# A change to a kernel

A Trainium2 kernel in Tile. Each change is traced through the code before it is run; then its result is given, and at the end why.

## The inputs

From the reference program:

~~~python
kernel_name = 'mk_seq_preln_d1_jaxref_r8_09df77'
_drawn_inputs = setup_inputs
def setup_inputs(seed: int=0):
    np.random.seed(seed)
    _w = jnp.asarray
    def _L0_attn_setup():
        import jax, jax.numpy as jnp
        import numpy as np
        HIDDEN = 512
        HEADS = 32
        D_K = HIDDEN // HEADS
        key = jax.random.key(seed)
        ks = jax.random.split(key, 5)
        scale = 1.0 / np.sqrt(HIDDEN)
        x = jax.random.normal(ks[0], (2, 256, HIDDEN), dtype=jnp.float32)
        w_q = jax.random.uniform(ks[1], (HIDDEN, HIDDEN), jnp.float32, -scale, scale)
        w_k = jax.random.uniform(ks[2], (HIDDEN, HIDDEN), jnp.float32, -scale, scale)
        w_v = jax.random.uniform(ks[3], (HIDDEN, HIDDEN), jnp.float32, -scale, scale)
        w_o = jax.random.uniform(ks[4], (HIDDEN, HIDDEN), jnp.float32, -scale, scale)
        return {'x': x, 'w_q': w_q, 'w_k': w_k, 'w_v': w_v, 'w_o': w_o}
    _L0_attn_in = _L0_attn_setup()
    def _L0_ffn_setup():
        import jax, jax.numpy as jnp
        import numpy as np
        import math
        SQRT7 = math.sqrt(7.0)
        EPS = 1e-05
        def int4_quant(x):
            beta = jnp.mean(jnp.abs(x), axis=-1, keepdims=True)
            x_q = jnp.clip(jnp.round(x * SQRT7 / (beta + EPS)), -8, 7)
            return x_q * (beta * SQRT7) / SQRT7
        def int8_quant(x):
            gamma = jnp.max(jnp.abs(x), axis=-1, keepdims=True)
            x_q = jnp.clip(jnp.round(x * 127.0 / (gamma + EPS)), -128, 127)
            return x_q * gamma / 127.0
        def bitlinear(x, w, scale):
            w_mean = jnp.mean(jnp.abs(w))
            w_q = jnp.clip(jnp.round(w / (w_mean + EPS)), -1.0, 1.0)
            w_eff = w_q * w_mean * scale
            return jnp.einsum('...i,oi->...o', x, w_eff)
        key = jax.random.key(seed)
        ks = jax.random.split(key, 4)
        H, I = (512, 1376)
        B, S = (2, 256)
        x = jax.random.normal(ks[0], (B, S, H), dtype=jnp.float32)
        w_gate = jax.random.uniform(ks[1], (I, H), jnp.float32, -1.0, 1.0) / np.sqrt(H)
        w_up = jax.random.uniform(ks[2], (I, H), jnp.float32, -1.0, 1.0) / np.sqrt(H)
        w_down = jax.random.uniform(ks[3], (H, I), jnp.float32, -1.0, 1.0) / np.sqrt(I)
        ones = jnp.ones((1,), jnp.float32)
        return {'x': x, 'w_gate': w_gate, 'w_up': w_up, 'w_down': w_down, 's_gate': ones, 's_up': ones, 's_down': ones}
    _L0_ffn_in = _L0_ffn_setup()
    _d = {'L0_attn_x': _L0_attn_in['x'], 'L0_attn_w_q': _L0_attn_in['w_q'], 'L0_attn_w_k': _L0_attn_in['w_k'], 'L0_attn_w_v': _L0_attn_in['w_v'], 'L0_attn_w_o': _L0_attn_in['w_o'], 'L0_ffn_w_gate': _L0_ffn_in['w_gate'], 'L0_ffn_w_up': _L0_ffn_in['w_up'], 'L0_ffn_w_down': _L0_ffn_in['w_down'], 'L0_ffn_s_gate': _L0_ffn_in['s_gate'], 'L0_ffn_s_up': _L0_ffn_in['s_up'], 'L0_ffn_s_down': _L0_ffn_in['s_down']}
    _x0 = _d['L0_attn_x']
    _d['L0_attn_x'] = jax.random.normal(jax.random.fold_in(jax.random.key(seed), 1), (2, 1024, 512), dtype=_x0.dtype)
    del _x0
    return _d
def setup_inputs(seed=0):
    import zlib
    import numpy as np
    out = dict(_drawn_inputs(seed))
    spreads = {}
    factors = {}
    for name, (base, spread) in spreads.items():
        noise = np.random.default_rng([zlib.crc32(name.encode()), seed]).standard_normal(out[name].shape)
        drawn = base * np.exp(spread * noise) if base else spread * noise
        out[name] = jnp.asarray(drawn.astype(out[name].dtype))
    for name, factor in factors.items():
        out[name] = (out[name] * factor).astype(out[name].dtype)
    return out
~~~

## The kernel

This version passes the check below. Parts that the changes do not touch are left out, as marked.

~~~python
import math
from collections import deque
from contextlib import ExitStack
import concourse.bass as bass
import concourse.tile as tile
from concourse import mybir
from concourse._compat import with_exitstack
from concourse.masks import make_identity
F32 = mybir.dt.float32
F32R = mybir.dt.float32r
BF16 = mybir.dt.bfloat16
FP8 = mybir.dt.float8e4
I32 = mybir.dt.int32
AF = mybir.ActivationFunctionType
ALU = mybir.AluOpType
AX = mybir.AxisListType
PSUM = bass.MemoryType.PSUM
DRAM = bass.MemoryType.DRAM
P = 128
SQRT7 = math.sqrt(7.0)
EPS = 1e-5
MAGIC = 1.5 * 2.0**23
RSQRT_SEED = 0x5F3759DF
SWAP16 = list(range(16, 32)) + list(range(16))
class Fillers:
    URGENT = 16
    WIDTH = {"proj": 4, "norm": 2, "ffn": 10, "back": 99}
    def __init__(self):
        self.now = self.slot = 0
        self.tasks = {kind: [] for kind in self.WIDTH}
        self.done = set()
        self.scores = 0
        self.held = []
        self.kind = "o"
    def add(self, name, gen, after=(), kind="proj", due=1e9):
        self.tasks[kind].append(
            {
                "name": name, "gen": gen, "after": set(after), "wake": 0, "take": False, "kind": "",
                "short": False, "due": due, "list": kind, "begun": False,
            }
        )
        self.tasks[kind].sort(key=lambda t: t["due"])
    def _bank(self):
        self.held = [x for x in self.held if x[1] is None or x[1] > self.now]
        kinds = [k for k, _ in self.held]
        if "o" not in kinds:
            return "o"
        return "s" if kinds.count("s") < self.scores else ""
    def _ready(self, task):
        if task["wake"] > self.now or not task["after"] <= self.done:
            return False
        return not task["take"] or self._bank()
    def _step(self, task):
        task["begun"] = True
        if task["take"]:
# ... lines 56 to 76 left out
    def _candidates(self):
        proj, norm, ffn = (self.tasks[k][: self.WIDTH[k]] for k in ("proj", "norm", "ffn"))
        urgent = [t for t in proj if t["due"] - self.slot < self.URGENT]
        return urgent + norm + ffn + proj[len(urgent) :]
    def urgent(self):
        return any(t["due"] - self.slot < self.URGENT for t in self.tasks["proj"])
    def left(self):
        return any(self.tasks.values())
    def _back(self):
        for task in list(self.tasks["back"]):
            if self._ready(task):
                self._step(task)
        for kind in ("proj", "norm"):
            for task in self.tasks[kind][: self.WIDTH[kind]]:
                if not task["begun"] and self._ready(task):
                    self._step(task)
    def run(self, budget, short=False):
        self._back()
        while budget > 0:
            task = next((t for t in self._candidates() if self._ready(t) and t["short"] >= short), None)
            if task is None:
                break
            budget -= self._step(task)
        self.now += 1
        return budget
    def turn(self):
        self._back()
        for task in self._candidates():
            while task in self.tasks[task["list"]] and self._ready(task):
                if self._step(task):
                    break
        self.now += 1
    def ensure(self, *names):
        start = self.now
        while not set(names) <= self.done:
            self.run(1e9)
            assert self.now - start < 400, names
@with_exitstack
# ... lines 115 to 129 left out
):
    nc = tc.nc
    ctx.enter_context(tc.manual_schedule())
    B, S, H = x.shape
    I = wgT.shape[1]
    NT = S // P
    KC = H // P
    NG = H // P
    QB = 512
    NQ = S // QB
    TQ = QB // P
    FC = (I + P - 1) // P
    SCALE = 0.25
    LEAD = 2
    const = ctx.enter_context(tc.tile_pool(name="const", bufs=1))
    sb = ctx.enter_context(tc.tile_pool(name="sb", bufs=1))
    sp = ctx.enter_context(tc.tile_pool(name="sp", bufs=3))
    dram = ctx.enter_context(tc.tile_pool(name="dram", bufs=1, space=DRAM))
    ps_s = ctx.enter_context(tc.tile_pool(name="ps_s", bufs=3, space=PSUM))
    ps_a = ctx.enter_context(tc.tile_pool(name="ps_a", bufs=1, space=PSUM))
    ps_o = ctx.enter_context(tc.tile_pool(name="ps_o", bufs=1, space=PSUM))
    fill = Fillers()
    eye = sb.tile([P, 512], F32, tag="tmp", name="eye", bufs=3)[:, :P]
    make_identity(nc, eye)
    identb = const.tile([P, P], BF16, name="identb")
    nc.vector.tensor_copy(identb, eye)
    identr = const.tile([P, P], F32R, name="identr")
    nc.vector.tensor_copy(identr, eye)
    ident = identr.bitcast(F32)
    onesr = const.tile([P, P], F32R, name="onesr")
# ... lines 160 to 162 left out
    lowrow = const.tile([P, 1], F32, name="lowrow")
# ... lines 164 to 166 left out
    second = const.tile([P, 1], I32, name="second")
# ... lines 168 to 170 left out
    negmagic = const.tile([P, 1], F32, name="negmagic")
    nc.vector.memset(negmagic, -MAGIC)
    mcols = [const.tile([P, TQ, P], F32R, name=f"mcols{k}") for k in range(2)]
    vst = [const.tile([P, 2, 4, 4, 32], F32, name=f"vst{k}") for k in range(1)]
# ... lines 175 to 180 left out
    wscale = [const.tile([P, 1], F32, name=f"wscale{m}") for m in range(3)]
    wg = const.tile([P, KC, I], FP8, name="wg")
    wu = const.tile([P, KC, I], FP8, name="wu")
    wd = const.tile([P, FC, H], FP8, name="wd")
    def wide(name):
        return sb.tile([P, 512], F32, tag="wide", name=name, bufs=2)
    def scores_psum(name):
        return ps_s.tile([P, 2, QB], F32, tag="s", name=name)
    def spare(name, dtype=F32, cols=512):
        if fill.kind == "s":
            return ps_s.tile([P, 2 * cols], dtype, tag="s", name=name)[:, :cols]
        return ps_o.tile([P, cols], dtype, tag="o", name=name)
    def inverse_root(dst, var, k, name):
        a = sp.tile([P, k], F32, tag="ra", name=f"ra_{name}")
        t = sp.tile([P, k], F32, tag="rt", name=f"rt_{name}")
        y = sp.tile([P, k], F32, tag="ry", name=f"ry_{name}")
        nc.vector.tensor_scalar(a, var, EPS, None, ALU.add)
        nc.vector.tensor_scalar(
            t.bitcast(I32), a.bitcast(I32), 1, None, ALU.logical_shift_right
        )
        nc.vector.tensor_scalar(
            y.bitcast(I32), t.bitcast(I32), -1, RSQRT_SEED, ALU.mult, ALU.add
        )
        for i in range(3):
            nc.vector.tensor_tensor(t, y, y, ALU.mult)
            nc.vector.scalar_tensor_tensor(t, t, -0.5, a, ALU.mult, ALU.mult)
            nc.vector.scalar_tensor_tensor(dst if i == 2 else y, t, 1.5, y, ALU.add, ALU.mult)
    xnT = {}
    def norm_inputs(b, half, fast, need=()):
        tiles = range(4 * half, 4 * half + 4)
        xs = {}
        for t in tiles:
            xs[t] = sb.tile([P, H], F32, tag="x", name=f"x_{b}_{t}", bufs=4)
            nc.sync.dma_start(xs[t], x[b, t * P : (t + 1) * P, :])
        yield ("gap", 4)
        mv = sp.tile([P, 4, 2], F32, tag="mv1", name=f"mv1_{b}_{half}")
        for i, t in enumerate(tiles):
            st = sp.tile([P, 6], F32, tag="bn", name=f"bn1_{b}_{t}")
# ... lines 219 to 221 left out
        r = sp.tile([P, 4], F32, tag="rstd1", name=f"rstd1_{b}_{half}")
# ... lines 223 to 225 left out
        xnT[b, half] = sb.tile([P, KC, QB], F32, tag=f"xnT{half}", name=f"xnT{b}_{half}")
# ... lines 227 to 241 left out
    qD = {
        (b, g, h): dram.tile([2, 8 * 32, QB], F32, name=f"qD_{b}_{g}_{h}")
# ... lines 244 to 247 left out
    kD = {(b, g): dram.tile([8 * 32, S], F32, name=f"kD_{b}_{g}") for b in range(B) for g in range(NG)}
    vD = {
        (b, g, s): dram.tile([P, NT, P], F32, name=f"vD_{b}_{g}_{s}")
# ... lines 251 to 254 left out
    wt = {}
    def done(names):
        while not set(names) <= fill.done:
            yield ("gap", 1)
    def proj_weights(ap, g, name):
        w = sb.tile([P, KC, P], F32, tag="w", name=name, bufs=4)
        nc.sync.dma_start(
            w, ap.rearrange("(c p) e -> p c e", p=P)[:, :, g * P : (g + 1) * P]
        )
        return w
    def project_qk(b, g, which, h, have):
# ... lines 266 to 275 left out
        ps = spare(f"ps{name}")
# ... lines 277 to 282 left out
        hi = sb.tile([P, QB], F32R, tag="hi", name=f"hi_{name}", bufs=2)
        lo = sb.tile([P, QB], F32R, tag="lo", name=f"lo_{name}", bufs=2)
        full = sb.tile([P, QB], F32, tag="full", name=f"full_{name}", bufs=1)
# ... lines 286 to 291 left out
        for l, part in enumerate((hi, lo)):
# ... lines 293 to 300 left out
    def doubled(w, s, name):
        d = sb.tile([P, 2, QB], F32, tag="e", name=name, bufs=4)[:, 0, :]
        d = d.rearrange("p (c r a d) -> p c r a d", c=KC, r=4, a=2)
        src = w.rearrange("p c (r s d) -> p c r s d", s=2, d=16)[:, :, :, s, :]
        for a in range(2):
            nc.gpsimd.tensor_copy(d[:, :, :, a, :], src)
        return d.rearrange("p c r a d -> p c (r a d)")
    def first_qk(n, which, h, w):
        b, hq, g, s = steps[n]
        name = f"{'qk'[which]}1_{n}_{h}"
        ps = spare(f"ps{name}")
# ... lines 312 to 315 left out
        if which == 0:
            qst[n] = [sb.tile([P, QB], F32R, tag="qst", name=f"qst_{n}_{l}", bufs=6) for l in range(2)]
# ... lines 318 to 320 left out
        if h == 0:
            kst[n] = sb.tile([P, S], F32R, tag="kst", name=f"kst_{n}", bufs=3)
        hi = sb.tile([P, QB], F32R, tag="hi", name=f"hi_{name}", bufs=2)
# ... lines 324 to 327 left out
    def step_k(n):
        b, _, g, s = steps[n]
        return kD[b, g].rearrange("(r s e) q -> s r e q", r=4, s=2)[s]
    def project_v(b, g, half, have):
        w = proj_weights(wvT, g, f"wv_{b}_{g}_{half}")
        yield ("gap", 4)
        yield from done(have)
        yield ("take",)
        ps = spare(f"psv_{b}_{g}_{half}")
# ... lines 337 to 358 left out
    steps = [
        (b, h, g, s) for b in range(B) for h in range(NQ) for g in range(NG) for s in range(2)
    ]
    kst, qst, vt = {}, {}, {}
    pm, mrow, probs = {}, {}, {}
    def load_k(n):
        kst[n] = sb.tile([P, S], F32R, tag="kst", name=f"kst_{n}", bufs=3)
        nc.sync.dma_start(kst[n].bitcast(F32), step_k(n))
    def load_q(n):
        b, h, g, s = steps[n]
        qst[n] = []
        for l in range(2):
            q = sb.tile([P, QB], F32R, tag="qst", name=f"qst_{n}_{l}", bufs=6)
            rows = qD[b, g, h][l].rearrange("(r s e) q -> s r e q", r=4, s=2)[s]
            nc.sync.dma_start(q.bitcast(F32), rows)
            qst[n].append(q)
    def load_v(n):
        b, h, g, s = steps[n]
        vt[n] = sb.tile([P, NT, 4, 32], F32, tag="v", name=f"v_{n}", bufs=2)
        nc.sync.dma_start(vt[n].rearrange("p t r e -> p (t r e)"), vD[b, g, s].rearrange("p t e -> p (t e)"))
    def max_tile(n, i, j):
        if i == 0 and n not in pm:
            pm[n] = sp.tile([P, TQ, 2, 4], F32, tag="pm", name=f"pm_{n}")
        return scores_psum(f"psm_{n}_{i}_{j}")
    def max_mm(n, i, j, ps, l):
        kh, t = divmod(i, TQ)
        for r in (2 * j, 2 * j + 1):
            rows = slice(32 * r, 32 * r + 32)
            nc.tensor.matmul(
                ps[:, r % 2, :],
                qst[n][l][rows, t * P : (t + 1) * P],
                kst[n][rows, kh * QB : (kh + 1) * QB],
                start=(l == 0),
                stop=(l == 1),
            )
    def max_reduce(n, i, j, ps):
        kh, t = divmod(i, TQ)
        nc.vector.tensor_reduce(pm[n][:, t, kh, 2 * j : 2 * j + 2], ps, AX.X, ALU.max, negate=True)
    def max_parts(n):
        m = sp.tile([P, TQ, 4], F32, tag="m", name=f"m_{n}")
        p = pm.pop(n)
        nc.vector.tensor_tensor(m, p[:, :, 0, :], p[:, :, 1, :], ALU.min)
        cols = mcols[n % 2].rearrange("p t (r c) -> p t r c", r=4)
        nc.vector.tensor_copy(cols[:, :, :, 0], m)
        nc.vector.tensor_tensor(cols[:, :, :, 1], m, cols[:, :, :, 0].bitcast(F32), ALU.subtract)
    def max_rows(n):
        ps = scores_psum(f"psn_{n}")[:, 0, :]
        for t in range(TQ):
            nc.tensor.matmul(
                ps[:, t * P : (t + 1) * P], mcols[n % 2][:, t, :], identr, start=True, stop=True
            )
        mrow[n] = sb.tile([P, QB], F32R, tag="mrow", name=f"mrow_{n}", bufs=2)
        nc.scalar.copy(mrow[n], ps)
    probs = {}
    def exp_mm(n, i, j, ps, l):
        for r in (2 * j, 2 * j + 1):
            rows = slice(32 * r, 32 * r + 32)
            if l < 2:
                left, right = kst[n][rows, i * P : (i + 1) * P], qst[n][l][rows, :]
            else:
                rows = slice(32 * r, 32 * r + 2)
                left, right = onesr[rows, :], mrow[n][rows, :]
            nc.tensor.matmul(ps[:, r % 2, :], left, right, start=(l == 0), stop=(l == 2))
    def exponentials(n, i, j, ps):
        e = sb.tile([P, 2, QB], F32, tag="e", name=f"e_{n}_{i}_{j}", bufs=4)
        nc.scalar.activation(e, ps, AF.Exp, scale=SCALE)
        probs.setdefault((n, i), {})[j] = e
    def scores(exps, maxs):
        es = [(*x, scores_psum(f"pse_{x[0]}_{x[1]}_{x[2]}")) for x in exps]
        ms = [(*x, max_tile(*x)) for x in maxs]
# ... lines 429 to 438 left out
    acc, po, OT = {}, {}, {}
    def weigh_values(n, i):
        if i == 0:
            acc[n] = ps_a.tile([P, QB], F32, tag="a", name=f"pso_{n}")
# ... lines 443 to 451 left out
        if i == NT - 1:
            po[n] = sb.tile([P, QB], F32, tag="po", name=f"po_{n}", bufs=3)
            nc.scalar.copy(po[n], acc[n])
    def normalise(n):
        b, h, g, _ = steps[n]
        p0, p1 = po.pop(n - 1), po.pop(n)
        dD = dram.tile([4, 2, QB], F32, name=f"dD_{n}")
        rD = dram.tile([4, 2, QB], F32, name=f"rD_{n}")
        yield ("gap", 3)
        for s, p in enumerate((p0, p1)):
            nc.sync.dma_start(dD[:, s, :], p[16 * (1 - s) :: 32, :])
        yield ("gap", 3)
        k = 8 * QB // P
        den = sp.tile([P, k], F32, tag="den", name=f"den_{n}", bufs=2)
        nc.sync.dma_start(den, bass.AP(dD.tensor, dD.offset, [[k, P], [1, k]]))
        yield ("gap", 4)
        nc.vector.copy_predicated(p0, second.to_broadcast([P, QB]), p1)
        nc.vector.reciprocal(den, den)
        yield ("gap", 2)
        nc.sync.dma_start(bass.AP(rD.tensor, rD.offset, [[k, P], [1, k]]), den)
        yield ("gap", 3)
        rden = sb.tile([P, QB], F32, tag="rden", name=f"rden_{n}", bufs=1)
        nc.sync.dma_start(
            rden, bass.AP(rD.tensor, rD.offset, [[QB, 8], [0, 16], [1, QB]])
        )
        yield ("gap", 4)
        OT[b, h, g] = sb.tile([P, QB], F32, tag="OT", name=f"OT_{b}_{h}_{g}", bufs=5)
        nc.gpsimd.tensor_tensor(OT[b, h, g], p0, rden, ALU.mult)
    def normalise_last(n):
        b, h, g, _ = steps[n]
        p0, p1 = po.pop(n - 1), po.pop(n)
        den = sb.tile([P, QB], F32, tag="rden", name=f"den_{n}", bufs=1)
        nc.scalar.copy(den, acc.pop(n))
        ot = sb.tile([P, QB], F32, tag="OT", name=f"OT_{b}_{h}_{g}", bufs=5)
        for i in range(TQ):
            cols = slice(i * P, (i + 1) * P)
            nc.vector.copy_predicated(den[:, cols], second.to_broadcast([P, P]), p0[:, cols])
            nc.vector.copy_predicated(p0[:, cols], second.to_broadcast([P, P]), p1[:, cols])
            nc.vector.stream_shuffle(den[:, cols], den[:, cols], SWAP16)
            nc.vector.reciprocal(den[:, cols], den[:, cols])
            nc.vector.tensor_tensor(ot[:, cols], p0[:, cols], den[:, cols], ALU.mult)
        OT[b, h, g] = ot
    wo = []
    def load_wo():
        for g in range(NG):
            t = const.tile([P, H], F32, name=f"wo{g}")
            nc.sync.dma_start(t, woT[g * P : (g + 1) * P, :])
            wo.append(t)
        yield ("gap", 1)
    mats = (
        [
            (ap, [(c, n, P, min(512, I - n)) for c in range(KC) for n in range(0, I, 512)])
            for ap in (wgT, wuT)
        ]
        + [(wdT, [(c, 0, min(P, I - c * P), H) for c in range(FC)])]
    )
    wsum, whalf = {}, {}
    def load_raw(m, i, name):
        ap, parts = mats[m]
        c, n, rows, cols = parts[i]
        t = sb.tile([P, 512], F32, tag="raw", name=f"{name}{m}_{c}_{n}", bufs=4)
        nc.gpsimd.dma_start(t[:rows, :cols], ap[c * P : c * P + rows, n : n + cols])
        return t
    def weight_sums():
        for m in range(3):
            wsum[m] = const.tile([P, 12], F32, name=f"wsum{m}")
            nc.gpsimd.memset(wsum[m], 0.0)
        todo = [(m, i) for m in range(3) for i in range(len(mats[m][1]))]
        raw = deque()
        for k in range(len(todo) + 3):
            if k < len(todo):
                raw.append(load_raw(*todo[k], "raw"))
            if k >= 3:
                m, i = todo[k - 3]
                c, n, rows, cols = mats[m][1][i]
                junk = sb.tile([P, 512], BF16, tag="junk", name=f"junk{m}_{i}", bufs=1)
# ... lines 528 to 534 left out
    def weight_means():
        tot = sp.tile([P, 3], F32, tag="wtot", name="wtot")
# ... lines 537 to 539 left out
        ps = spare("pswm")
        nc.tensor.matmul(ps[:, 0:3], ones, tot, start=True, stop=True)
        mean = sp.tile([P, 3], F32, tag="wmean", name="wmean")
# ... lines 543 to 547 left out
        h = const.tile([P, 3, 2], F32, name="whalf")
# ... lines 549 to 551 left out
    def weight_quant(m):
        h = whalf[0]
        parts = mats[m][1]
        raw = deque(load_raw(m, i, "raws") for i in range(2))
        yield ("gap", 2)
        for i, (c, n, rows, cols) in enumerate(parts):
# ... lines 558 to 560 left out
            low = sb.tile([P, 512], BF16, tag="low", name=f"low{m}_{i}", bufs=2)[:rows, :cols]
# ... lines 562 to 568 left out
    x2, stat = {}, {}
    def until(*what):
        while any(order >= 0 and f"{stage}_{order}" not in fill.done for stage, order in what):
            yield ("gap", 1)
    def output_proj(b, h, tiles):
        k = f"{b}_{h}_{tiles[0]}"
        w = len(tiles)
        xr = {}
        def residual(i):
            t = h * TQ + i
            xr[i] = wide(f"xr_{b}_{t}")
            nc.sync.dma_start(xr[i], x[b, t * P : (t + 1) * P, :])
        residual(tiles[0])
        mv = sp.tile([P, TQ, 2], F32, tag="mv2", name=f"mv2_{k}", bufs=3)[:, :w, :]
        for j, i in enumerate(tiles):
            if j + 1 < w:
                residual(tiles[j + 1])
            yield ("take",)
            ps = spare(f"psy_{b}_{h}_{i}")
            for g in range(NG):
                while (b, h, g) not in OT:
                    yield ("gap", 1)
                nc.tensor.matmul(
                    ps,
                    OT[b, h, g][:, i * P : (i + 1) * P],
                    wo[g],
                    start=(g == 0),
                    stop=(g == NG - 1),
                )
                if g < NG - 1:
                    yield ("pe", 860.0)
            yield from until(("ffn", (b * NQ + h) * TQ + i - 6))
            x2[b, h, i] = sb.tile([P, H], F32, tag="x2", name=f"x2_{b}_{h}_{i}", bufs=6)
            nc.vector.tensor_tensor(x2[b, h, i], ps, xr.pop(i), ALU.add)
            yield ("give",)
            yield ("pe", 860.0)
            st = sp.tile([P, 6], F32, tag="bn", name=f"bn2_{b}_{h}_{i}")
            nc.vector.bn_stats(st, x2[b, h, i])
            nc.vector.bn_aggr(mv[:, j, :], st)
        r, neg, dev, beta, a, c3, cg = (
            sp.tile([P, TQ], F32, tag=tag, name=f"{tag}_{k}", bufs=3)[:, :w]
            for tag in ("rstd2", "neg", "dev", "beta", "a4", "c3", "cg")
        )
        inverse_root(r, mv[:, :, 1], w, f"2_{k}")
        nc.vector.tensor_scalar(neg, mv[:, :, 0], -1.0, None, ALU.mult)
        yield ("gap", 1)
        for j, i in enumerate(tiles):
            junk = sb.tile([P, 512], BF16, tag="junk", name=f"junkx_{b}_{h}_{i}", bufs=1)
            nc.scalar.activation(
                junk, x2[b, h, i], AF.Abs, bias=neg[:, j : j + 1], accum_out=dev[:, j : j + 1]
            )
        yield ("gap", 1)
        nc.vector.scalar_tensor_tensor(beta, dev, 1.0 / H, r, ALU.mult, ALU.mult)
        nc.vector.tensor_scalar(a, beta, EPS, None, ALU.add)
        nc.vector.reciprocal(a, a)
        nc.vector.scalar_tensor_tensor(a, a, SQRT7, r, ALU.mult, ALU.mult)
        nc.vector.tensor_scalar(cg, beta, wscale[0], None, ALU.mult)
        nc.vector.tensor_tensor(cg, cg, cg, ALU.mult)
        nc.vector.scalar_tensor_tensor(c3, beta, wscale[1], cg, ALU.mult, ALU.mult)
        for j, i in enumerate(tiles):
            stat[b, h, i] = (mv[:, j, 0:1], a[:, j : j + 1], c3[:, j : j + 1])
    chunks = [(n, min(512, I - n)) for n in range(0, I, 512)]
    xqT, inter, iq = {}, {}, {}
    def ffn_input(b, h, i, last):
        k = f"{b}_{h}_{i}"
        order = (b * NQ + h) * TQ + i
        yield from until(("input", order - 1), ("product", order - 2))
        mean, a, _ = stat[b, h, i]
        xt = x2[b, h, i]
        xn = sb.tile([P, H], F32, tag="tmp", name=f"xn2_{k}", bufs=3)
# ... lines 639 to 644 left out
        xq = sb.tile([P, H], BF16, tag="xq", name=f"xq_{k}", bufs=1)
# ... lines 646 to 649 left out
        ps = spare(f"psxq_{k}", BF16, 1024)
        for c in range(KC):
            nc.tensor.transpose(ps[:, c * P : (c + 1) * P], xq[:, c * P : (c + 1) * P], identb)
        xqT[order] = sb.tile([P, KC, P], BF16, tag="xqT", name=f"xqT_{k}", bufs=2)
# ... lines 654 to 657 left out
    chunks = [(n, min(512, I - n)) for n in range(0, I, 512)]
    def ffn_product(b, h, i, last):
        k = f"{b}_{h}_{i}"
        order = (b * NQ + h) * TQ + i
        yield from until(("input", order), ("product", order - 1), ("quant", order - 2))
        xT = xqT.pop(order)
        inter[order] = sb.tile([P, I], F32, tag="inter", name=f"inter_{k}", bufs=2)
        g2 = {}
        def product(name, w, n, size):
            ps = spare(name)[:, :size]
            for c in range(KC):
                nc.tensor.matmul(
                    ps, xT[:, c, :], w[:, c, n : n + size], start=(c == 0), stop=(c == KC - 1)
                )
            return ps
        def gate(j):
            n, size = chunks[j]
            yield ("take",)
            ps = product(f"pg_{k}_{n}", wg, n, size)
            g2[j] = sb.tile([P, 512], F32, tag="g2", name=f"g2_{k}_{n}", bufs=2)[:, :size]
            nc.scalar.activation(g2[j], ps, AF.Relu)
            if last:
                nc.scalar.activation(g2[j], g2[j], AF.Square)
            else:
                nc.gpsimd.tensor_tensor(g2[j], g2[j], g2[j], ALU.mult)
            yield ("give",)
            yield ("pe", 900.0)
        def up(j):
            n, size = chunks[j]
            yield ("take",)
            ps = product(f"pu_{k}_{n}", wu, n, size)
            nc.vector.tensor_tensor(inter[order][:, n : n + size], ps, g2.pop(j), ALU.mult)
            yield ("give",)
            yield ("pe", 900.0)
        for f, j in ((gate, 0), (gate, 1), (up, 0), (gate, 2), (up, 1), (up, 2)):
            yield from f(j)
    def ffn_output(b, h, i, last):
        k = f"{b}_{h}_{i}"
        t = h * TQ + i
        order = (b * NQ + h) * TQ + i
        yield from until(("product", order))
        c3 = stat[b, h, i][2]
        v = inter.pop(order)
        gm, d, f, cd = (
            sp.tile([P, 1], F32, tag=s, name=f"{s}_{k}", bufs=4) for s in ("gm", "d8", "f8", "cd")
        )
        nc.vector.tensor_reduce(gm, v, AX.X, ALU.max, apply_absolute_value=True)
# ... lines 705 to 713 left out
        iq = sb.tile([P, I], BF16, tag="iq", name=f"iq_{k}", bufs=2)
        nc.scalar.activation(iq, v, AF.Identity, bias=negmagic)
# ... lines 716 to 718 left out
        iqT = sb.tile([P, FC, P], BF16, tag="iqT", name=f"iqT_{k}", bufs=1)
        for first, end in ((0, 8), (8, FC)):
# ... lines 721 to 736 left out
        yield ("gap", 1)
        yield ("take",)
        py = spare(f"py_{k}")
        for c in range(FC):
            rows = min(P, I - c * P)
            nc.tensor.matmul(
                py, iqT[:rows, c, :], wd[:rows, c, :], start=(c == 0), stop=(c == FC - 1)
            )
            if c in (3, 7):
                yield ("pe", 900.0)
        fill.done.add(f"down_{order}")
        y = sb.tile([P, H], F32, tag="tmp", name=f"y_{k}", bufs=3)
        nc.vector.scalar_tensor_tensor(y, py, cd, x2.pop((b, h, i)), ALU.mult, ALU.add)
        yield ("give",)
        yield ("pe", 700.0)
        yield ("gap", 2)
        nc.sync.dma_start(out[b, t * P : (t + 1) * P, :], y)
    def now(gen):
        for _ in gen:
            pass
    firsts = [norm_inputs(0, half, True) for half in range(2)]
    next(firsts[0])
    wk1 = proj_weights(wkT, 0, "wk1")
    wq1 = proj_weights(wqT, 0, "wq1")
    for k, ap in enumerate((s_gate, s_up, s_down)):
        t = const.tile([P, 1], F32, name=f"scale{k}")
        nc.sync.dma_start(t, ap.partition_broadcast(P))
        s_sb.append(t)
    early = [project_v(0, 0, half, ["ln_0_1"]) for half in range(2)]
    for gen in early:
        next(gen)
    next(firsts[1])
    w2 = {(s, k): doubled(w, s, f"w{'qk'[k]}2_{s}") for s in range(2) for k, w in ((1, wk1), (0, wq1))}
    for _ in range(5):
        next(firsts[0])
    fill.kind = "s"
    now(firsts[0])
    for _ in range(5):
# ... lines 775 to 777 left out
    fill.kind = "o"
    def first(n, *which):
        for k, h in which:
            yield ("take",)
            first_qk(n, k, h, w2[n, k])
            yield ("give",)
            yield ("pe", 3440.0)
    def keep_keys():
        yield ("gap", 2)
        for n in range(2):
            nc.sync.dma_start(step_k(n), kst[n].bitcast(F32))
    def due_k(n):
        return NT * n - 5
    def due_v(n):
        return NT * n + 8
# ... lines 793 to 799 left out
    for half in range(2):
# ... lines 801 to 803 left out
    for b in range(B):
# ... lines 805 to 814 left out
        for g in range(NG):
            n = first_step[b, 0, g]
            if b or g:
                fill.add(f"k_{b}_{g}_0", project_qk(b, g, 1, 0, have[:1]), due=due_k(n))
                fill.add(f"k_{b}_{g}_1", project_qk(b, g, 1, 1, have), [f"k_{b}_{g}_0"], due=due_k(n))
                fill.add(f"q_{b}_{g}_0", project_qk(b, g, 0, 0, have[:1]), due=due_k(n))
                for half in range(2):
                    fill.add(f"v_{b}_{g}_{half}", project_v(b, g, half, [have[half]]), due=due_v(n))
            fill.add(f"q_{b}_{g}_1", project_qk(b, g, 0, 1, have), due=due_k(first_step[b, 1, g]))
    LE = NT + LEAD
    NSTEP = len(steps)
    fill.add("sums", weight_sums(), ["first_1"], "back")
    fill.add("wo", load_wo(), ["sums"], "back")
    fill.add("means", weight_means(), ["sums"], "back")
    for m in range(3):
        fill.add(f"quant{m}", weight_quant(m), [f"quant{m - 1}"] if m else ["means"], "back")
    ffns = deque()
    for b in range(B):
        for h in range(NQ):
            last = b == B - 1 and h == NQ - 1
            ready = [f"norm_{b}_{h}_{g}" for g in range(NG - last)] + ["wo"]
            for tiles in ((0, 1), (2, 3)) if b == B - 1 else (tuple(range(TQ)),):
                name = f"out_{b}_{h}_{tiles[0]}"
                ffns.append((name, output_proj(b, h, tiles), ready, 0))
                for i in tiles:
                    order = (b * NQ + h) * TQ + i
                    quants = [f"quant{m}" for m in range(3)]
                    for stage, gen in (("input", ffn_input), ("product", ffn_product), ("ffn", ffn_output)):
                        after = [name] if stage == "input" else quants
                        due = 3 * order + {"input": 5, "product": 3, "ffn": 1}[stage]
                        ffns.append((f"{stage}_{order}", gen(b, h, i, last), after, due))
    def feed():
        while ffns and set(ffns[0][2]) <= fill.done | {ffns[0][2][0]}:
            name, gen, after, due = ffns.popleft()
            fill.add(name, gen, after, "ffn", due)
    SHARE, MORE = 1300.0, 1800.0
    left = 0.0
    for T in range(LE + NT * NSTEP + 1):
        fill.slot = T
        ne, ie = divmod(T - LE, NT)
        nm, im = divmod(T, NT)
        nw, iw = divmod(T - LE - 1, NT)
        fill.scores = int(T < LE - 1 or T >= NT * NSTEP)
# ... lines 858 to 863 left out
        if (T - 8) % NT == 0 and 0 <= (T - 8) // NT < NSTEP:
# ... lines 865 to 867 left out
            load_v(n)
        if T in (TQ, NT):
            fill.ensure(f"first_{T // NT}")
        if im == 0 and 0 < nm <= NSTEP:
            max_parts(nm - 1)
        exps = [(ne, ie, j) for j in range(2)] if 0 <= ne < NSTEP else []
        maxs = [(nm, im, j) for j in (1, 0)] if nm < NSTEP else []
        mixed = bool(exps and maxs)
        if mixed:
            scores(exps[:1], maxs[:1])
        elif exps:
            scores(exps, [])
        if 0 <= nw < NSTEP:
            weigh_values(nw, iw)
            if iw == NT - 1 and nw % 2 and nw < NSTEP - 1:
                b, h, g, _ = steps[nw]
                fill.add(f"norm_{b}_{h}_{g}", normalise(nw), (), "back")
        feed()
        fill.run(100.0, short=True)
        if mixed:
            scores(exps[1:], maxs[1:])
        elif maxs:
            scores([], maxs)
        if im == 1 and 0 < nm <= NSTEP:
            max_rows(nm - 1)
        share = MORE if fill.urgent() else SHARE
        left = fill.run(min(share + left, share))
    fill.scores = 3
    normalise_last(NSTEP - 1)
    while ffns or fill.left():
        feed()
        fill.turn()
def kernel(
    L0_attn_x,
    L0_attn_w_q,
    L0_attn_w_k,
    L0_attn_w_v,
    L0_attn_w_o,
    L0_ffn_w_gate,
    L0_ffn_w_up,
    L0_ffn_w_down,
    L0_ffn_s_gate,
    L0_ffn_s_up,
    L0_ffn_s_down,
):
    import numpy as np
    import concourse.bacc as bacc
    from concourse.bass_utils import run_bass_kernel_spmd
    given = {
        "x": L0_attn_x,
        "wqT": np.asarray(L0_attn_w_q).T,
        "wkT": np.asarray(L0_attn_w_k).T,
        "wvT": np.asarray(L0_attn_w_v).T,
        "woT": np.asarray(L0_attn_w_o).T,
        "wgT": np.asarray(L0_ffn_w_gate).T,
        "wuT": np.asarray(L0_ffn_w_up).T,
        "wdT": np.asarray(L0_ffn_w_down).T,
        "s_gate": L0_ffn_s_gate,
        "s_up": L0_ffn_s_up,
        "s_down": L0_ffn_s_down,
    }
    nc = bacc.Bacc("TRN2", target_bir_lowering=False, num_devices=1)
    arrays, args = {}, []
    for name, a in given.items():
        a = np.ascontiguousarray(a)
        arrays[f"in_{name}"] = a
        args.append(
            nc.dram_tensor(f"in_{name}", a.shape, mybir.dt.from_np(a.dtype), kind="ExternalInput").ap()
        )
    shape = arrays["in_x"].shape
    args.append(nc.dram_tensor("out", shape, F32, kind="ExternalOutput").ap())
    with tile.TileContext(nc) as tc:
        kernel_body(tc, *args)
    r = run_bass_kernel_spmd(nc, [arrays], core_ids=[0])
    return r.results[0]["out"]
~~~

## The check

Each version is built for the chip and then run in the instruction-level simulator with its race detector on. The run must end, and the outputs must be finite and agree with the reference within bounds. A version can fail by a data race, a semaphore race, a deadlock, NaN or inf, wrong values, a read of memory that it has not written, or a refusal by the build. The simulator fills memory that was never written with NaN and refuses most reads of bytes that still belong to an earlier tile. Tile gives a tile its slot at its first write; tiles of one tag take their slots in the order in which the code first writes them, while other ready work may be reordered; a deadlock over slots is found when the kernel is built. The race detector takes semaphore waits and drains, with what follows from them, as order. Queue order serves between TensorE's matmuls and transposes, except in the row-tile case below; on another engine it does not order a compute instruction's write after an earlier compute instruction's read, whatever the distance. It also counts as data races, when nothing orders them, two engines on one PSUM bank and 32-partition quadrant, reads included; two matmuls from different row tiles of one tiling mode into one bank and quadrant; and two Pool instructions in which different Q7 cores both read or both write the same 16 partitions, the cores being counted from each operand's start partition. A wait on an engine's compute instruction covers its earlier compute instructions. Most reads of SBUF or PSUM bytes last written under another tensor's name are refused, padding included.

## Change 1, to the kernel above

~~~diff
--- before.py
+++ after.py
@@ -111,6 +111,53 @@
         while not set(names) <= self.done:
             self.run(1e9)
             assert self.now - start < 400, names
+class Line:
+    AHEAD = 0.4
+    LAG = {"PE": 0.3, "ACT": 0.15, "DVE": 0.1, "POOL": 0.15}
+    def __init__(self, banks):
+        self.banks = banks
+        self.open = [0.0] * len(banks)
+        self.engine = dict.fromkeys(self.LAG, 0.0)
+        self.events = {}
+        self.tasks = []
+    def add(self, gen, order):
+        self.tasks.append({"gen": gen, "order": order, "ready": 0.0, "want": next(gen), "bank": None})
+    def _start(self, task):
+        engine, _, what = task["want"]
+        after = what.get("after", ())
+        if not all(e in self.events for e in after):
+            return None
+        start = max([task["ready"], self.engine[engine]] + [self.events[e] for e in after])
+        if what.get("bank"):
+            start = max(start, min(self.open))
+        return start
+    def run(self):
+        while self.tasks:
+            found = None
+            for task in self.tasks:
+                start = self._start(task)
+                if start is None:
+                    continue
+                key = start + self.AHEAD * task["order"]
+                if found is None or key < found[0]:
+                    found = (key, start, task)
+            _, start, task = found
+            engine, us, what = task["want"]
+            if what.get("bank"):
+                k = self.open.index(min(self.open))
+                self.open[k] = 1e9
+                task["bank"] = k
+            self.bank = self.banks[task["bank"]] if task["bank"] is not None else None
+            self.engine[engine] = start + us
+            task["ready"] = start + us + self.LAG[engine]
+            if what.get("done"):
+                self.events[what["done"]] = task["ready"]
+            if what.get("free"):
+                self.open[task["bank"]] = task["ready"]
+            try:
+                task["want"] = next(task["gen"])
+            except StopIteration:
+                self.tasks.remove(task)
 @with_exitstack
 def kernel_body(
     ctx: ExitStack,
@@ -477,20 +524,29 @@
         yield ("gap", 4)
         OT[b, h, g] = sb.tile([P, QB], F32, tag="OT", name=f"OT_{b}_{h}_{g}", bufs=5)
         nc.gpsimd.tensor_tensor(OT[b, h, g], p0, rden, ALU.mult)
-    def normalise_last(n):
-        b, h, g, _ = steps[n]
-        p0, p1 = po.pop(n - 1), po.pop(n)
-        den = sb.tile([P, QB], F32, tag="rden", name=f"den_{n}", bufs=1)
-        nc.scalar.copy(den, acc.pop(n))
-        ot = sb.tile([P, QB], F32, tag="OT", name=f"OT_{b}_{h}_{g}", bufs=5)
-        for i in range(TQ):
-            cols = slice(i * P, (i + 1) * P)
-            nc.vector.copy_predicated(den[:, cols], second.to_broadcast([P, P]), p0[:, cols])
-            nc.vector.copy_predicated(p0[:, cols], second.to_broadcast([P, P]), p1[:, cols])
-            nc.vector.stream_shuffle(den[:, cols], den[:, cols], SWAP16)
-            nc.vector.reciprocal(den[:, cols], den[:, cols])
-            nc.vector.tensor_tensor(ot[:, cols], p0[:, cols], den[:, cols], ALU.mult)
-        OT[b, h, g] = ot
+    tokens = {}
+    def divide(ps, s, tiles):
+        ps = ps.rearrange("p (t r e) -> p t r e", r=4, e=32)
+        n = ps.shape[1]
+        r = sp.tile([P, TQ, 4, 1], F32, tag="den", name=f"rtok_{s}_{tiles.start}", bufs=2)[:, :n]
+        nc.vector.reciprocal(r, ps[:, :, :, 16 * (1 - s) : 16 * (1 - s) + 1])
+        nc.vector.tensor_tensor(
+            tokens[0].rearrange("p t (r e) -> p t r e", r=4)[:, tiles, :, 16 * s : 16 * s + 16],
+            ps[:, :, :, 16 * s : 16 * s + 16],
+            r.to_broadcast([P, n, 4, 16]),
+            ALU.mult,
+        )
+    def first_tokens(n):
+        tokens[0] = sb.tile([P, TQ, P], F32, tag="full", name="tokens", bufs=1)
+        p = po.pop(n)
+        yield ("gap", 2)
+        yield ("take",)
+        ps = spare(f"pst_{n}")
+        for t in range(TQ):
+            nc.tensor.transpose(ps[:, t * P : (t + 1) * P], p[:, t * P : (t + 1) * P], ident)
+        divide(ps, 0, slice(0, TQ))
+        yield ("give",)
+        yield ("pe", 900.0)
     wo = []
     def load_wo():
         for g in range(NG):
@@ -751,6 +807,215 @@
         yield ("pe", 700.0)
         yield ("gap", 2)
         nc.sync.dma_start(out[b, t * P : (t + 1) * P, :], y)
+    def partial_output(b, h):
+        xr = {}
+        def residual(i):
+            t = h * TQ + i
+            xr[i] = wide(f"xr_{b}_{t}")
+            nc.sync.dma_start(xr[i], x[b, t * P : (t + 1) * P, :])
+        residual(0)
+        for i in range(TQ):
+            if i + 1 < TQ:
+                residual(i + 1)
+            yield ("take",)
+            ps = spare(f"psy_{b}_{h}_{i}")
+            for g in range(NG - 1):
+                nc.tensor.matmul(
+                    ps, OT[b, h, g][:, i * P : (i + 1) * P], wo[g], start=(g == 0), stop=(g == NG - 2)
+                )
+                if g < NG - 2:
+                    yield ("pe", 860.0)
+            yield from until(("ffn", (b * NQ + h) * TQ + i - 6))
+            x2[b, h, i] = sb.tile([P, H], F32, tag="x2", name=f"x2_{b}_{h}_{i}", bufs=6)
+            nc.vector.tensor_tensor(x2[b, h, i], ps, xr.pop(i), ALU.add)
+            yield ("give",)
+            yield ("pe", 860.0)
+    def the_end(n):
+        b, h, g, _ = steps[n]
+        twos = [scores_psum(f"end_{k}") for k in range(3)]
+        banks = [two[:, j, :] for two in twos for j in range(2)]
+        banks.append(ps_o.tile([P, 512], F32, tag="o", name="end_o"))
+        banks.append(ps_a.tile([P, 512], F32, tag="a", name="end_a"))
+        line = Line(banks)
+        p1 = po.pop(n)
+        ot = sb.tile([P, QB], F32, tag="OT", name=f"OT_{b}_{h}_{g}", bufs=5)
+        stats = sp.tile([P, TQ, 2], F32, tag="mv2", name="mv2_end", bufs=3)
+        names = ("rstd2", "neg", "dev", "beta", "a4", "c3", "cg")
+        r, neg, dev, beta, a, c3, cg = (
+            sp.tile([P, TQ], F32, tag=tag, name=f"{tag}_end", bufs=3) for tag in names
+        )
+        def values(k):
+            tiles = slice(2 * k, 2 * k + 2)
+            cols = [slice(t * P, (t + 1) * P) for t in (2 * k, 2 * k + 1)]
+            yield "PE", 0.6, {"bank": True}
+            ps = line.bank[:, : 2 * P]
+            for j in range(2):
+                nc.tensor.transpose(ps[:, j * P : (j + 1) * P], p1[:, cols[j]], ident)
+            yield "DVE", 0.6, {"free": True}
+            divide(ps, 1, tiles)
+            yield "PE", 0.6, {"bank": True}
+            ps = line.bank[:, : 2 * P]
+            for j in range(2):
+                nc.tensor.transpose(ps[:, j * P : (j + 1) * P], tokens[0][:, 2 * k + j, :], ident)
+            yield "ACT", 0.4, {"free": True, "done": f"ot{k}"}
+            nc.scalar.copy(ot[:, 2 * k * P : 2 * (k + 1) * P], ps)
+        def output(i):
+            yield "PE", 1.8, {"bank": True, "after": (f"ot{i // 2}",)}
+            ps = line.bank
+            xt = x2[b, h, i]
+            nc.tensor.matmul(ps, ident, xt, start=True, stop=False)
+            nc.tensor.matmul(ps, ot[:, i * P : (i + 1) * P], wo[g], start=False, stop=True)
+            yield "ACT", 0.6, {}
+            nc.scalar.copy(xt, ps)
+            yield "DVE", 0.9, {"free": True, "done": f"moments{i}"}
+            st = sp.tile([P, 6], F32, tag="bn", name=f"bn2_end_{i}")
+            nc.vector.bn_stats(st, ps)
+            nc.vector.bn_aggr(stats[:, i, :], st)
+        def scales(k):
+            c = slice(2 * k, 2 * k + 2)
+            yield "DVE", 0.2, {"after": tuple(f"moments{i}" for i in (2 * k, 2 * k + 1)), "done": f"neg{k}"}
+            nc.vector.tensor_scalar(neg[:, c], stats[:, c, 0], -1.0, None, ALU.mult)
+            yield "DVE", 2.5, {"done": f"rstd{k}"}
+            inverse_root(r[:, c], stats[:, c, 1], 2, f"2_end_{k}")
+            yield "DVE", 1.3, {"after": (f"dev{2 * k}", f"dev{2 * k + 1}"), "done": f"scale{k}"}
+            nc.vector.scalar_tensor_tensor(beta[:, c], dev[:, c], 1.0 / H, r[:, c], ALU.mult, ALU.mult)
+            nc.vector.tensor_scalar(a[:, c], beta[:, c], EPS, None, ALU.add)
+            nc.vector.tensor_scalar(cg[:, c], beta[:, c], wscale[0], None, ALU.mult)
+            nc.vector.reciprocal(a[:, c], a[:, c])
+            nc.vector.tensor_tensor(cg[:, c], cg[:, c], cg[:, c], ALU.mult)
+            nc.vector.scalar_tensor_tensor(a[:, c], a[:, c], SQRT7, r[:, c], ALU.mult, ALU.mult)
+            nc.vector.scalar_tensor_tensor(c3[:, c], beta[:, c], wscale[1], cg[:, c], ALU.mult, ALU.mult)
+        def deviation(i):
+            yield "ACT", 0.9, {"after": (f"neg{i // 2}",), "done": f"dev{i}"}
+            junk = sb.tile([P, 512], BF16, tag="junk", name=f"junkx_end_{i}", bufs=1)
+            nc.scalar.activation(
+                junk, x2[b, h, i], AF.Abs, bias=neg[:, i : i + 1], accum_out=dev[:, i : i + 1]
+            )
+        def place(tag, shape, k, bufs):
+            return [sb.tile(shape, F32, tag=tag, name=f"end_{tag}_{j}", bufs=bufs) for j in range(k)]
+        quad = [t.bitcast(BF16) for t in place("qst", [P, QB], TQ, 6)]
+        xqs, xT = [q[:, :H] for q in quad], [q[:, H:].rearrange("p (c t) -> p c t", c=KC) for q in quad]
+        xns = place("raw", [P, 512], TQ, 4)
+        v = place("inter", [P, I], 2, 2)
+        for half in range(2):
+            v.append(place(f"xnT{half}", [P, KC * QB], 1, 1)[0][:, :I])
+        iq = [sb.tile([P, I], BF16, tag="iq", name=f"end_iq_{j}", bufs=2) for j in range(2)]
+        iq += [t.bitcast(BF16)[:, :I] for t in place("v", [P, NT * P], 2, 2)]
+        pairs = place("e", [P, 2, QB], 4, 4)
+        iqT = [t.bitcast(BF16)[:, : FC * P] for t in place("kst", [P, S], 3, 3)]
+        iqT.append(pairs.pop().rearrange("p j q -> p (j q)").bitcast(BF16)[:, : FC * P])
+        g2 = [t[:, j, :] for t in pairs for j in range(2)]
+        def inputs(i):
+            mean, scale = stats[:, i, 0:1], a[:, i : i + 1]
+            first = i == 0
+            yield ("DVE", 0.5, {"after": ("scale0",)}) if first else ("POOL", 1.1, {"after": (f"scale{i // 2}",)})
+            xn, xq = xns[i], xqs[i]
+            (nc.vector if first else nc.gpsimd).tensor_scalar(xn, x2[b, h, i], mean, scale, ALU.subtract, ALU.mult)
+            yield "DVE", 0.8, {}
+            nc.vector.tensor_scalar(xn, xn, -8.0, 7.0, ALU.max, ALU.min)
+            nc.vector.tensor_scalar(xq, xn, MAGIC, -MAGIC, ALU.add, ALU.add)
+            yield "PE", 0.35, {"bank": True}
+            ps = line.bank.bitcast(BF16)
+            for c in range(KC):
+                nc.tensor.transpose(ps[:, c * P : (c + 1) * P], xq[:, c * P : (c + 1) * P], identb)
+            yield "ACT", 0.5, {"free": True, "done": f"x{i}"}
+            nc.scalar.copy(xT[i].rearrange("p c t -> p (c t)"), ps[:, : KC * P])
+        def product(w, i, n, size):
+            ps = line.bank[:, :size]
+            for c in range(KC):
+                nc.tensor.matmul(
+                    ps, xT[i][:, c, :], w[:, c, n : n + size], start=(c == 0), stop=(c == KC - 1)
+                )
+            return ps
+        def gate(i, j):
+            n, size = chunks[j]
+            k = len(chunks) * i + j
+            t = g2[k % len(g2)][:, :size]
+            yield "PE", 0.0021 * size, {"bank": True, "after": (f"x{i}",)}
+            ps = product(wg, i, n, size)
+            yield "ACT", 0.6, {"free": True, "after": (f"p{k - len(g2)}",) if k >= len(g2) else ()}
+            nc.scalar.activation(t, ps, AF.Relu)
+            yield "ACT", 0.6, {"done": f"g{k}"}
+            nc.scalar.activation(t, t, AF.Square)
+        def up(i, j):
+            n, size = chunks[j]
+            k = len(chunks) * i + j
+            yield "PE", 0.0021 * size, {"bank": True, "after": (f"x{i}",)}
+            ps = product(wu, i, n, size)
+            yield "DVE", 0.7, {"free": True, "after": (f"g{k}",), "done": f"p{k}"}
+            nc.vector.tensor_tensor(v[i][:, n : n + size], ps, g2[k % len(g2)][:, :size], ALU.mult)
+        halves = ((0, 8), (8, FC))
+        scale = {}
+        def scale_out(i):
+            gm, d, f, cd = (
+                sp.tile([P, 1], F32, tag=t, name=f"{t}_end_{i}", bufs=4) for t in ("gm", "d8", "f8", "cd")
+            )
+            cc = c3[:, i : i + 1]
+            yield "DVE", 1.6, {"after": tuple(f"p{len(chunks) * i + j}" for j in range(len(chunks)))}
+            nc.vector.tensor_reduce(gm, v[i], AX.X, ALU.max, apply_absolute_value=True)
+            yield "DVE", 0.8, {}
+            nc.vector.tensor_scalar(gm, gm, cc, None, ALU.mult)
+            nc.vector.tensor_scalar(d, gm, EPS, None, ALU.add)
+            nc.vector.tensor_scalar(cd, gm, 1.0 / 127.0, wscale[2], ALU.mult, ALU.mult)
+            nc.vector.reciprocal(d, d)
+            nc.vector.tensor_scalar(f, d, 127.0, cc, ALU.mult, ALU.mult)
+            scale[i] = cd
+            for k, (first, end) in enumerate(halves):
+                cols = slice(first * P, min(end * P, I))
+                yield "DVE", (0.75, 0.3)[k], {"done": f"v{i}_{k}"}
+                nc.vector.tensor_scalar(v[i][:, cols], v[i][:, cols], f, MAGIC, ALU.mult, ALU.add)
+        def down_part(i, k):
+            first, end = halves[k]
+            cols = slice(first * P, min(end * P, I))
+            yield "ACT", (1.1, 0.45)[k], {"after": (f"v{i}_{k}",)}
+            nc.scalar.activation(iq[i][:, cols], v[i][:, cols], AF.Identity, bias=negmagic)
+            yield "PE", (0.6, 0.3)[k], {"bank": True}
+            ps = line.bank.bitcast(BF16)
+            for c in range(first, end):
+                rows = min(P, I - c * P)
+                nc.tensor.transpose(
+                    ps[:rows, (c - first) * P : (c - first + 1) * P], iq[i][:, c * P : c * P + rows], identb
+                )
+            yield "ACT", (1.0, 0.6)[k], {"free": True, "done": f"t{i}_{k}"}
+            full = min(end, I // P)
+            nc.scalar.copy(iqT[i][:, first * P : full * P], ps[:, : (full - first) * P])
+            if full < end:
+                rows = I - full * P
+                nc.scalar.copy(
+                    iqT[i][:rows, full * P : end * P], ps[:rows, (full - first) * P : (end - first) * P]
+                )
+        def down(i):
+            t = h * TQ + i
+            yield "PE", 1.9, {"bank": True, "after": (f"t{i}_0",)}
+            ps = line.bank
+            def part(first, end):
+                for c in range(first, end):
+                    rows = min(P, I - c * P)
+                    nc.tensor.matmul(
+                        ps, iqT[i][:rows, c * P : (c + 1) * P], wd[:rows, c, :], start=(c == 0), stop=(c == FC - 1)
+                    )
+            part(*halves[0])
+            yield "PE", 0.7, {"after": (f"t{i}_1",)}
+            part(*halves[1])
+            yield "DVE", 0.75, {"free": True}
+            y = xns[i]
+            nc.vector.scalar_tensor_tensor(y, ps, scale[i], x2.pop((b, h, i)), ALU.mult, ALU.add)
+            nc.sync.dma_start(out[b, t * P : (t + 1) * P, :], y)
+        for k in range(2):
+            line.add(values(k), 2 * k)
+            line.add(scales(k), 2 * k)
+        for i in range(TQ):
+            line.add(output(i), 2 * (i // 2))
+            line.add(deviation(i), 2 * (i // 2))
+            line.add(inputs(i), i)
+            for j in range(len(chunks)):
+                line.add(gate(i, j), i)
+                line.add(up(i, j), i)
+            line.add(scale_out(i), i)
+            for k in range(2):
+                line.add(down_part(i, k), i)
+            line.add(down(i), i)
+        line.run()
     def now(gen):
         for _ in gen:
             pass
@@ -833,6 +1098,9 @@
         for h in range(NQ):
             last = b == B - 1 and h == NQ - 1
             ready = [f"norm_{b}_{h}_{g}" for g in range(NG - last)] + ["wo"]
+            if last:
+                ffns.append((f"part_{b}_{h}", partial_output(b, h), ready, 100))
+                continue
             for tiles in ((0, 1), (2, 3)) if b == B - 1 else (tuple(range(TQ)),):
                 name = f"out_{b}_{h}_{tiles[0]}"
                 ffns.append((name, output_proj(b, h, tiles), ready, 0))
@@ -882,6 +1150,8 @@
             if iw == NT - 1 and nw % 2 and nw < NSTEP - 1:
                 b, h, g, _ = steps[nw]
                 fill.add(f"norm_{b}_{h}_{g}", normalise(nw), (), "back")
+            if iw == NT - 1 and nw == NSTEP - 2:
+                fill.add("tokens", first_tokens(nw), (), "ffn", 0)
         feed()
         fill.run(100.0, short=True)
         if mixed:
@@ -892,11 +1162,10 @@
             max_rows(nm - 1)
         share = MORE if fill.urgent() else SHARE
         left = fill.run(min(share + left, share))
-    fill.scores = 3
-    normalise_last(NSTEP - 1)
     while ffns or fill.left():
         feed()
         fill.turn()
+    the_end(NSTEP - 1)
 def kernel(
     L0_attn_x,
     L0_attn_w_q,
~~~

### Trace

1. Hunks in the order of the diff.
 - `class Line`: pure Python emission order, with `open` (8 entries), `events` and `engine`.
 - `normalise_last` is removed. `divide` and `first_tokens` arrive, using tag "full" (1 slot, [P,TQ,P] F32), tag "den" (2 slots) and one spare PSUM bank.
 - `partial_output`: tags "wide" and "x2", and a spare bank.
 - `the_end`: all 3 "s" tiles plus "o" and "a", so 8 banks. It reuses tags OT, mv2, the seven statistics, qst, raw, inter, xnT0/1, iq, v, e, kst, gm, d8, f8, cd, bn and junk.
 - The last block queues `part_1_1` with due 100, and "tokens" is queued at `nw == NSTEP - 2`.
 - `fill.scores = 3` is dropped, and `the_end(NSTEP - 1)` comes after the drain.

2. Layout of the division. `normalise` takes denominators from `p[16 * (1 - s) :: 32]`: rows 16, 48, 80, 112 for s=0 and rows 0, 32, 64, 96 for s=1. Where `second` holds it takes p1, so the values of s=1 sit in rows 16..31 of each 32. After a transpose rows become columns. `divide` reads `16 * (1 - s) : 16 * (1 - s) + 1` and values `16 * s : 16 * s + 16`. The two agree.

3. Who writes `tokens` before it is transposed back? `divide(ps, 0, slice(0, TQ))` writes columns 0..15 of every 32 for all four tiles. `divide(ps, 1, tiles)` writes 16..31 for tiles 2k and 2k+1, and the transposes of those same tiles follow in the same generator. Every byte is written under the name "tokens". The VectorE multiply has one PSUM input (`ps`) and an SBUF `r`, which respects the Trainium skill's PSUM limit of one PSUM tensor input.

4. `po` and `acc`. `weigh_values` copies `acc[n]` into `po[n]` at `i == NT - 1` for every n, the last included. `po[NSTEP-2]` is popped by `first_tokens`, and `po[NSTEP-1]` by `the_end`. `normalise` is not added for the last step (`nw < NSTEP - 1`), so nothing pops twice. The bank "end_a" follows the copy that releases the accumulator.

5. Can `partial_output` hang on x2? With i=0..3 the order is 12..15 and it waits for ffn_6..ffn_9. At i=3 the live tiles are 10, 11, 12, 13, 14, 15: six for six slots. It holds a bank while it waits. After T reaches NT*NSTEP, `fill.scores` is 1, so `_bank` still offers the other of "o" and one "s". The ffn tasks it waits for each take one bank at a time. Dropping the value 3 narrows this but does not close it off. `_step` is left out; `take`/`give` have the same form as in `output_proj`. The names `input_12` and up no longer exist, and nobody left waits for them.

6. `Line.run` emission. `events[...]` is set and then `next(task["gen"])` emits the code after that yield in the same turn, so a task that sees an event is always emitted after its producer. `line.bank` is read right after the yield that took it.

7. Can a held bank be taken? With all eight at 1e9, `open.index(min(self.open))` would return a held one. That needs every holder stuck, since a holder that can move has a finite start.
 - `values`, `inputs`, `output` and `down_part` always move on.
 - `up(i,j)` waits for g{k}. `gate(i,j)` is added before it with the same start and order, and `key < found[0]` is strict, so the gate takes its bank first.
 - `gate` for k=6..11 waits for p{k-6}, that is p0..p5. `up(0,0)` to `up(1,2)` have a lower order and an earlier x event, so they have taken their banks.
 - `down` waits for t{i}_1, at most four of them, leaving four banks for `down_part`.
 No full stall arises.

8. First trip: eight zeros in `open` give banks 0, 1, 2... in order, so "s" tiles 0, 1, 2 are first written in order. All are allocated after the drain, and no further tile of these tags comes. Slots of "s" last used by 32-row matmuls pass only after their readers finish, by the slot wait.

9. Slot counts in `the_end`: qst 4 of 6, raw 4 of 4, inter 2 of 2, xnT 1 each, v 2 of 2, e 4 of 4, kst 3 of 3, iq 2 of 2, gm/d8/f8/cd 4 of 4. The earlier owners were all emitted before this function. No tag is new and no shape exceeds its tag's (v 4096 B, xnT 8192 B, e 4096 B), so no space sum is due.

10. Reuse inside these tiles.
 - g2 has 3 pairs × 2 = 6 buffers. k=6 writes buffer 0 only after p0 is emitted, and k=11 after p5.
 - `y = xns[i]` is written long after `xq` was made from it.
 - `xT[i]` and `xqs[i]` split 1024 bf16 at 512.
 - `iqT` needs 11*128 = 1408 bf16 of 2048.

11. Ragged last chunk. I=1376 gives FC=11 and rows=96 at c=10. Half 1 copies columns 1024..1279 in full, then `[:rows, 1280:1408]` from `ps[:rows, 256:384]`. `down` reads `[:rows]` only. Half 0 fills 8*128 bf16 = 2048 B, exactly one bank. The chunks 512+512+352 cover `v[i]` before the reduction.

12. `output`: `ident` times x2 with start, then `ot` times `wo[g]` with stop, into the same bank and full 128 rows, gives the sum. ScalarE writes `xt` after the matmul read it (Tile waits). ScalarE and VectorE then both read that bank. Is that a bank conflict? They touch one tile, and Tile orders any two engines on one bank of a tensor, so it is closed.

13. `down` splits its group while other matmuls run in other banks. `start` is only at c=0, and its bank stays at 1e9 in `open` until `free`, so no other start clears its bits.

14. Arithmetic of scales. `a`, `cg` and `c3` repeat the formulas of `output_proj`. `cd` is gm·c3/127·wscale2 and f is 127·c3/(gm·c3+EPS), which matches the int8 rule. The comparison lines in `ffn_output` are left out, but the reference agrees. The dev slices are written by `accum_out` before `scale{k}`.

15. Operands. GpSimd `tensor_scalar` works on SBUF only. bf16 transposes write unit-step even runs through `line.bank.bitcast(BF16)`. Bitcasts from 4 to 2 bytes are new here: printed code only casts same-size types. The Trainium skill does not say how the builder reshapes them. The slices used fit a doubled last dimension, and nothing printed contradicts it.

16. Forecast. No fault was followed to a failure. The riskiest new access is the reuse of eight hand-managed banks, closed by `self.open[k] = 1e9` with the gate-before-up order. Some doubt stays with the narrowing bitcast and the draining loop. A pass is expected.

Verdict before the run: it passes the check (chance of passing: 82 in 100).

### Result

The version passed the check.

## Why change 1 passed

A near version deadlocked:

~~~text
DeadlockException: Deadlock detected!
Tile end_1_12817 (needed by I-12860, InstMatmult from kernel.py::858) is waiting for a slot of tag 's' of pool 'ps_s' (bufs=3); all of that tag's slots are held by end_0_12814, end_0_12815, end_1_12816.
If the tiles on a line above must be live at the same time, raise bufs= for their tag or give some of them another tag.
  line 1201, in kernel: with tile.TileContext(nc) as tc:
~~~

From that version to this one (the hunks that bear on the fault; 7 others are left out):

~~~diff
--- before.py
+++ after.py
@@ -833,5 +833,6 @@
     def the_end(n):
         b, h, g, _ = steps[n]
-        banks = [ps_s.tile([P, 2, 512], F32, tag="s", name=f"end_{k}")[:, j, :] for k in range(3) for j in range(2)]
+        twos = [scores_psum(f"end_{k}") for k in range(3)]
+        banks = [two[:, j, :] for two in twos for j in range(2)]
         banks.append(ps_o.tile([P, 512], F32, tag="o", name="end_o"))
         banks.append(ps_a.tile([P, 512], F32, tag="a", name="end_a"))
~~~

The easiest place to break is the set of PSUM tiles that `the_end` keeps for its whole length. `Line` reuses entries of `banks` again and again, so each tile behind an entry stays live until its last use. Pool `ps_s` has `bufs=3` for tag "s", each slot [P, 2, 512] F32, or two 2 KiB banks.

`twos = [scores_psum(f"end_{k}") for k in range(3)]` makes three tiles, and `banks = [two[:, j, :] for two in twos for j in range(2)]` only slices them. Three tiles meet three slots and give six entries; "o" and "a" bring the list to eight.

The near version called `ps_s.tile(...)` inside the comprehension over both `k` and `j`. That made six full-size tiles and kept one half of each. Its message fits exactly: end_1_12817, the fourth tile, waits while end_0_12814, end_0_12815 and end_1_12816 hold all three slots. Each name occurs twice because `k` repeats for both values of `j`. The holders are likely used again later in the emitted order, so they cannot be released first.

The deciding rule is in the message: tiles live at once must not outnumber `bufs`. Other tags that the newer version keeps live also fit, among them "e" 4 of 4, "kst" 3 of 3, "raw" 4 of 4. Whether the near version would have stalled on those after the PSUM cure was not run.

On a chip. No chip run of this version is shown, and a pass in the simulator leaves that open.

The trace in hindsight. The forecast was right. Step 8, with step 1's "all 3 "s" tiles", decided it: three tiles, no further one of the tag. Step 9 did the same count for the SBUF tags, and step 7 showed that the emission cannot hand out a bank still held. The pass settles, for this build and the simulator, step 15's doubt about the 4-to-2-byte `bitcast` and step 5's doubt about the drain after `fill.scores = 3` went. Step 5 rested on the left-out `_step`, step 2 on the left-out fill of `second`, and step 14 on partly left-out formulas in `ffn_output`. Step 8 itself never set three tiles against the six entries cut from them; only step 1's "so 8 banks" implies that count, and it is where the near version slipped.

To carry over. When a change keeps a list of PSUM banks live and reuses it by hand, count the `tile()` calls, not the slices, against the tag's `bufs`. A tile call inside a comprehension over the halves of a two-bank tile takes a whole slot for each half.
